# A change to a kernel

A Trainium2 kernel in raw Bass. Each change is traced through the code before it is run; then its result is given, and at the end why.

## The inputs

From the reference program:

~~~python
kernel_name = 'mk_seq_postln_d2_jaxref_r8_7c21d0'
~~~

The reference program's inputs, by name, type and shape:

~~~text
L0_attn_x: float32 [4, 1024, 128]
L0_attn_Wq: float32 [128, 128]
L0_attn_Wk: float32 [128, 128]
L0_attn_Wv: float32 [128, 128]
L0_attn_Wo: float32 [128, 128]
L0_ffn_router_W: float32 [128, 8]
L0_ffn_router_b: float32 [8]
L0_ffn_ln_g: float32 [8, 128]
L0_ffn_ln_b: float32 [8, 128]
L0_ffn_W1: float32 [8, 128, 512]
L0_ffn_b1: float32 [8, 512]
L0_ffn_W2: float32 [8, 512, 128]
L0_ffn_b2: float32 [8, 128]
L1_attn_Wq: float32 [128, 128]
L1_attn_Wk: float32 [128, 128]
L1_attn_Wv: float32 [128, 128]
L1_attn_Wbeta: float32 [128, 16]
L1_attn_b_beta: float32 [16]
L1_attn_Wo: float32 [128, 128]
L1_attn_b_o: float32 [128]
L1_attn_ln_g: float32 [128]
L1_attn_ln_b: float32 [128]
L1_ffn_norm1_w: float32 [128]
L1_ffn_norm2_w: float32 [128]
L1_ffn_wq: float32 [128, 128]
L1_ffn_wk: float32 [128, 128]
L1_ffn_wv: float32 [128, 128]
L1_ffn_wo: float32 [128, 128]
L1_ffn_router_w: float32 [128, 8]
L1_ffn_sh_gate: float32 [128, 256]
L1_ffn_sh_up: float32 [128, 256]
L1_ffn_sh_down: float32 [256, 128]
L1_ffn_e_gate: float32 [8, 128, 256]
L1_ffn_e_up: float32 [8, 128, 256]
L1_ffn_e_down: float32 [8, 256, 128]
~~~

## The kernel

This version passes the check below. Parts that the changes do not touch are left out, as marked.

~~~python
from contextlib import ExitStack
import concourse.bass as bass
from concourse import mybir
F32 = mybir.dt.float32
BF16 = mybir.dt.bfloat16
ALU = mybir.AluOpType
ACT = mybir.ActivationFunctionType
AX = mybir.AxisListType
P = 128
B, T = 4, 1024
NT = T // P
H, HD = 16, 8
G = 4
UPB = H // G
NU = B * UPB
HALF = 512
CH = B * T // HALF
CT = HALF // P
E = 8
BANKS = 4
PARTS = 3
KROWS = PARTS * PARTS * HD
KMAX = 96
SCALE = float(HD) ** -0.5
MASKED = -1.0e30
LN_EPS = 1e-05
RMS_EPS = 1e-06
FULL = [[(0, 0, HALF, ()), (HALF, HALF, HALF, ())] for _ in range(NT)]
def banded_segments():
    out = [[(0, 0, HALF, ((P, HALF - P, "row0", P),)), (HALF, HALF, HALF, ((0, HALF, "row0", HALF),))],
           [(0, 0, 3 * P, ((0, P, "first", 0), (2 * P, P, "first", 2 * P)))]]
    for r in range(2, NT):
        n = (min(r + 2, NT) - (r - 1)) * P
        masks = ((0, P, "band", 0), (2 * P, P, "band", 2 * P))
        out.append([(0, (r - 1) * P, n, masks[:n // P - 1]), (n, 0, 1, ())])
    return out
BANDED = banded_segments()
class Chain:
    def __init__(self, engine, semaphore, base=0):
        self.engine, self.semaphore, self.base, self.k = engine, semaphore, base, 0
    def mark(self, instruction):
        self.k += 1
        instruction.then_inc(self.semaphore, 1)
    def settle(self):
        self.engine.wait_ge(self.semaphore, self.base + self.k)
    def do(self, instruction):
        self.mark(instruction)
        self.settle()
def apart(engine, passed):
    engine.sem_inc(passed, 1)
def new_semaphore(nc, M, name):
    handle = nc.alloc_semaphore(name)
    M["semaphores"].append(handle)
    return handle
def clear_semaphores(nc, M):
    nc.clear_and_free_semaphores(M["semaphores"])
    nc.all_engine_barrier()
# ... lines 58 to 64 stand in the diff
    apart(dve, passed)
# ... lines 66 to 79 stand in the diff
    return last
def make_rstd(pool, chain, rstd, src, tmp, minus_half, scale, eps, stats_ready, rstd_ready, occasion, passed):
    pool.wait_ge(stats_ready, occasion + 1)
    apart(pool, passed)
    chain.do(pool.tensor_scalar(tmp, src, scale, eps, ALU.mult, ALU.add))
    pool.tensor_tensor(rstd, tmp, minus_half, ALU.pow).then_inc(rstd_ready, 1)
def setup(nc, A, M):
    with ExitStack() as ctx:
        sem = lambda name: new_semaphore(nc, M, "su_" + name)
        sb = lambda name, shape, dt=F32: ctx.enter_context(nc.sbuf_tensor("su_" + name, shape, dt))
        pt = ctx.enter_context(nc.psum_tensor("su_pt", [P, 8, HALF], F32))
        flip = sb("flip", [P, 5, P])
        wo_nat = sb("wo_nat", [P, P])
        wo_sp = sb("wo_sp", [P, UPB, G, 32])
        qvT = sb("qvT", [P, 2, P])
        group = sb("group", [P, P])
        wbeta = sb("wbeta", [P, H])
        rows = sb("rows", [P, P])
        weights_in, consts, masks, placed = sem("weights_in"), sem("consts"), sem("masks"), sem("placed")
        spread, flipped, kept, folded = sem("spread"), sem("flipped"), sem("kept"), sem("folded")
        pool_chain = sem("pool_chain")
        block = ctx.enter_context(nc.Block())
        NB1 = E * (A["L0_ffn_b1"].shape[1] // P)
        loads = [(flip[:, n, :], A[k][:, :]) for n, k in enumerate(
            ["L0_attn_Wq", "L0_attn_Wk", "L0_attn_Wv", "L1_attn_Wq", "L1_attn_Wv"])]
        loads += [(wo_nat[:], A["L0_attn_Wo"]), (wbeta[:], A["L1_attn_Wbeta"])]
        loads += [(M["w1d"][:, 1, :], A["L1_attn_Wk"]), (M["w1d"][:, 4, :], A["L1_attn_Wo"])]
        loads += [(M["w1a"][:, n, :], A[k]) for n, k in enumerate(["L1_ffn_wq", "L1_ffn_wk", "L1_ffn_wv"])]
        row = lambda k: A[k].unsqueeze(0).broadcast_to([P, P])
        loads += [(M["bo"][:], row("L1_attn_b_o")), (M["lng"][:], row("L1_attn_ln_g")),
                  (M["lnb"][:], row("L1_attn_ln_b"))]
        loads += [(M["norm"][:, 0:1], A["L1_ffn_norm1_w"].unsqueeze(1)),
                  (M["norm"][:, 1:2], A["L1_ffn_norm2_w"].unsqueeze(1))]
        loads += [(M["rw"][:, 0, :], A["L0_ffn_router_W"]), (M["rw"][:, 1, :], A["L1_ffn_router_w"]),
                  (M["rb"][:], A["L0_ffn_router_b"].unsqueeze(0).broadcast_to([P, E]))]
        bb = A["L1_attn_b_beta"].unsqueeze(1).broadcast_to([H, HD])
        NLOAD = len(loads) + 1
        @block.sync
        def _(sp):
            for dst, src in loads:
                sp.dma_start(dst, src).then_inc(weights_in, 16)
            sp.dma_start(M["bbeta"][:], bb).then_inc(weights_in, 16)
            sp.wait_ge(consts, 3)
            sp.dma_start(rows[0:E, :], A["L0_ffn_ln_g"]).then_inc(placed, 16)
            sp.dma_start(rows[E:2 * E, :], A["L0_ffn_ln_b"]).then_inc(placed, 16)
            sp.dma_start(rows[2 * E:2 * E + NB1, :],
                         A["L0_ffn_b1"].rearrange("e (f p) -> (e f) p", p=P)).then_inc(placed, 16)
            wo = A["L1_ffn_wo"].rearrange("(g j d) n -> j d g n", j=G, d=HD)
            for j in range(G):
                sp.dma_start(M["wop1"][32 * j:32 * j + HD, :, :], wo[j]).then_inc(placed, 16)
            sp.wait_ge(placed, 16 * (G + 3))
        @block.gpsimd
        def _(pool):
            ch = Chain(pool, pool_chain)
# ... lines 134 to 137 left out
            for t in (M["identF"], M["identB"], M["row0"], M["first"], M["band"], M["before"]):
# ... lines 139 to 141 left out
            for t in (M["identF"], M["identB"]):
# ... lines 143 to 148 left out
            ch.do(pool.affine_select(out=g3, in_=g3, compare_op=ALU.is_ge, fill=0.0, base=0,
                                     pattern=[[-HD, H], [0, HD]], channel_multiplier=1))
            ch.do(pool.affine_select(out=g3, in_=g3, compare_op=ALU.is_ge, fill=0.0, base=HD - 1,
# ... lines 152 to 182 left out
        def _(pe):
# ... lines 184 to 186 left out
            for n in range(3):
                pe.transpose(pt[:, 0, n * P:(n + 1) * P], flip[:, n, :], M["identF"][:])
            for n in range(2):
                pe.transpose(pt[:, 1, n * P:(n + 1) * P], flip[:, 3 + n, :], M["identF"][:])
            for g in range(UPB):
                last = pe.transpose(pt[:, 2, g * P:(g + 1) * P], wo_sp[:, g].rearrange("p j c -> p (j c)"),
                                    M["identF"][:])
# ... lines 194 to 196 left out
            pe.transpose(pt[:, 3, 2 * P:3 * P], rows[:], M["identF"][:])
# ... lines 198 to 200 left out
def read_x(nc, A, M):
    with ExitStack() as ctx:
        sem = lambda name: new_semaphore(nc, M, "rx_" + name)
        xb = ctx.enter_context(nc.sbuf_tensor("rx_xb", [P, NT, P], F32))
        pt = ctx.enter_context(nc.psum_tensor("rx_pt", [P, NT, P], F32))
# ... lines 206 to 209 left out
        def _(sp):
            sp.dma_start(xb[:], x[0]).then_inc(x_in, 16)
            with sp.Fori(1, B) as b:
                sp.wait_ge(taken, b)
                sp.wait_ge(flipped, b)
                apart(sp, M["passed"])
                sp.dma_start(xb[:], x[b]).then_inc(x_in, 16)
        @block.vector
        def _(dve):
            with dve.Fori(0, B) as b:
# ... lines 220 to 222 left out
        def _(pe):
            with pe.Fori(0, B) as b:
                pe.wait_ge(x_in, 16 * b + 16)
                pe.wait_ge(freed, b + 1)
                for t in range(NT):
                    last = pe.transpose(pt[:, t, :], xb[:, t, :], M["identF"][:])
                last.then_inc(flipped, 1)
        @block.scalar
        def _(act):
            act.sem_inc(freed, 1)
            with act.Fori(0, B) as b:
                act.wait_ge(flipped, b + 1)
                act.activation(M["XT"][:, b, :], pt[:].rearrange("p t c -> p (t c)"), ACT.Copy).then_inc(freed, 1)
def project_qkv(nc, M, name, src, w):
    with ExitStack() as ctx:
        sem = lambda n: new_semaphore(nc, M, f"{name}_{n}")
        sb = lambda n, shape, dt=F32: ctx.enter_context(nc.sbuf_tensor(f"{name}_{n}", shape, dt))
        ps = lambda n: ctx.enter_context(nc.psum_tensor(f"{name}_{n}", [P, T], F32))
# ... lines 241 to 246 left out
        projected, first, second, third = sem("projected"), sem("first"), sem("second"), sem("third")
# ... lines 248 to 256 left out
        def _(pe):
            with pe.Fori(0, B) as b:
                for n in range(2):
                    pe.wait_ge(rest1, 2 * b + n + 1)
                    for half in range(2):
                        c = slice(half * HALF, (half + 1) * HALF)
                        last = pe.matmul(prod[n][:, c], w[:, n, :], src[:, b, c], start=True, stop=True)
                    last.then_inc(projected, 1)
                pe.wait_ge(v_kept, b + 1)
                for half in range(2):
                    c = slice(half * HALF, (half + 1) * HALF)
                    last = pe.matmul(pv[:, c], w[:, 2, :], src[:, b, c], start=True, stop=True)
# ... lines 269 to 271 left out
                for t in range(NT):
                    c = slice(t * P, (t + 1) * P)
                    last = pe.transpose(pvt[:, c], vT[:, c], M["identF"][:])
                last.then_inc(v_flipped, 1)
        @block.scalar
        def _(act):
            act.sem_inc(v_kept, 1)
            with act.Fori(0, B) as b:
                for n in range(2):
                    act.wait_ge(projected, 2 * b + n + 1)
# ... lines 282 to 290 left out
        def _(dve):
            dve.sem_inc(rest1, 2)
            dve.sem_inc(v_stored, 1)
            dve.sem_inc(third, 1)
            with dve.Fori(0, B) as b:
# ... lines 296 to 311 left out
        def _(sp):
            sp.sem_inc(parts_out, 1)
            sp.sem_inc(v_flipped, 1)
            with sp.Fori(0, B) as b:
                for n in range(2):
                    sp.wait_ge(third, 2 * b + n + 2)
                    apart(sp, M["passed"])
# ... lines 319 to 323 left out
                apart(sp, M["passed"])
                sp.dma_start(M["v9"].rearrange("(b g) p t j d -> b p g (t j d)", g=UPB)[b],
                             v9[:].rearrange("p g t j d -> p g (t j d)")).then_inc(v_out, 16)
            sp.wait_ge(parts_out, 32 * UPB * B + 1)
            sp.wait_ge(v_out, 16 * B + 16)
def attend(nc, M, name, segments):
    with ExitStack() as ctx:
        sem = lambda n: new_semaphore(nc, M, f"{name}_{n}")
        sb = lambda n, shape, dt=F32: ctx.enter_context(nc.sbuf_tensor(f"{name}_{n}", shape, dt))
# ... lines 333 to 341 left out
        warm = sb("warm", [P, 2])
# ... lines 343 to 371 left out
        def scores(pe, dst, left, right, j, r, segs, at):
            for c0, t0, n, masks in segs:
                c = c0 - at
                last = pe.matmul(dst[:, c:c + n], left[:, j, r * P:(r + 1) * P], right[:, j, t0:t0 + n],
                                 start=True, stop=not masks, skip_group_check=True)
                for m, (first, cols, mask, m0) in enumerate(masks):
                    last = pe.matmul(dst[:, c + first:c + first + cols], M["identB"][:], M[mask][:, m0:m0 + cols],
# ... lines 379 to 388 left out
        def flip_max(pe, buf, n, parity):
            pe.wait_ge(one_free, n + 2)
            pe.transpose(one[parity][:, 0:P], negmax[buf][:], M["identF"][:]).then_inc(one_ready, 2)
# ... lines 392 to 412 left out
        def pe_unit(pe, i, m):
# ... lines 414 to 428 left out
            step = 0
            for item in range(ITEMS):
# ... lines 431 to 433 left out
                for n_piece, (c0, n, segs) in enumerate(pieces(r)):
                    pe.wait_ge(prob_ready, STEPS * u + step + 1)
                    last = scores(pe, st[:, step % 2, :], K[buf], Q[buf], j, r, segs, c0)
                    last.then_inc(st_ready, 1)
                    step += 1
# ... lines 439 to 459 left out
        def _(pe):
# ... lines 461 to 469 left out
            with pe.Fori(0, LOOPS) as i:
# ... lines 471 to 478 left out
        def _(act):
            act.activation(warm[:], M["norm"][:], ACT.Exp)
            act.sem_inc(prob_ready, 2)
            act.sem_inc(o_kept, 2)
            def exponentials(u, item):
                r, j = divmod(item, G)
                step = G * sum(wide[:r]) + j * wide[r]
                if j == 0:
                    act.wait_ge(prob_free, u * NT + r + 1)
                for c0, n, _ in pieces(r):
                    act.wait_ge(st_ready, u * STEPS + step + 1)
                    act.activation(prob[:, r % 2, j, c0:c0 + n], st[:, step % 2, 0:n], ACT.Exp,
                                   scale=SCALE).then_inc(prob_ready, 1)
                    step += 1
            def keep(u, n):
                if n == 0:
                    act.wait_ge(o_half, u + 1)
                else:
                    act.wait_ge(prob_free, u * NT + NT + 2)
                c = slice(0, HALF) if halved == (n == 0) else slice(HALF, T)
                act.activation(M["OT"][:, u, c], o[:, c], ACT.Copy).then_inc(o_kept, 1)
# ... lines 500 to 502 left out
            with act.Fori(0, NU - 1) as u:
                for item in range(START, ITEMS):
                    exponentials(u, item)
                for item in range(START):
                    exponentials(u + 1, item)
                    if item == START - 3:
                        keep(u, 0)
                keep(u, 1)
            for item in range(START, ITEMS):
                exponentials(NU - 1, item)
            for n in range(2):
                keep(NU - 1, n)
        @block.vector
        def _(dve):
# ... lines 517 to 519 left out
            dve.sem_inc(one_free, 2)
# ... lines 521 to 527 left out
            def split_max(v, n):
                chain = Chain(dve, split_chain, v * 3)
                dve.wait_ge(one_ready, n + 2)
                m = one[0][0:32, 0:P]
                chain.do(dve.tensor_copy(mparts[:, 0, :], m))
                chain.do(dve.tensor_tensor(mrest[:], m, mparts[:, 0, :], ALU.subtract))
                dve.sem_inc(one_free, 2)
                chain.do(dve.tensor_copy(mparts[:, 1, :], mrest[:]))
# ... lines 536 to 538 left out
            with dve.Fori(0, NU // NBUF) as i:
# ... lines 540 to 545 left out
        def _(pool):
# ... lines 547 to 553 left out
            pool.sem_inc(prob_free, 2)
            pool.wait_ge(inverted, 1)
            pool.memset(recip[:], 1.0).then_inc(inverted, 1)
            with pool.Fori(0, NU) as u:
                pool.wait_ge(o_kept, 2 * u + 4)
                apart(pool, M["passed"])
# ... lines 560 to 565 left out
                apart(pool, M["passed"])
# ... lines 567 to 569 left out
                apart(pool, M["passed"])
# ... lines 571 to 574 left out
                apart(pool, M["passed"])
                pool.tensor_tensor(M["OT"][:, u, :], M["OT"][:, u, :], recip[:], ALU.mult).then_inc(o_done, 1)
                pool.wait_ge(o_done, u + 1)
        @block.sync
        def _(sp):
            sp.wait_ge(clean_pool, 2 * NBUF + 1)
            def load(v, s):
                for i in range(PARTS):
                    for j in range(PARTS):
                        rows = slice((PARTS * i + j) * HD, (PARTS * i + j + 1) * HD)
                        sp.dma_start(Q[s][rows], qparts[v, i]).then_inc(qk_in[s], 16)
                        sp.dma_start(K[s][rows], kparts[v, j]).then_inc(qk_in[s], 16)
                sp.dma_start(Q[s][KROWS:KROWS + PARTS],
                             zero3[:].unsqueeze(1).broadcast_to([PARTS, G, T])).then_inc(qk_in[s], 16)
                sp.dma_start(vu[s][:], M["v9"][v]).then_inc(v_in[s], 16)
            def send_max(v, s):
                sp.wait_ge(max_split, v + 1)
                for i in range(PARTS):
                    row = Q[s][KROWS + i:KROWS + i + 1].rearrange("o h (r a) -> o (h r) a", a=P)
                    sp.dma_start(row, mparts[:, i, :]).then_inc(max_in, 16)
            for v in range(NBUF):
                load(v, v)
            send_max(0, 0)
            with sp.Fori(0, NU // NBUF - 1) as i:
                for s in range(NBUF):
                    send_max(i * NBUF + s + 1, (s + 1) % NBUF)
                    sp.wait_ge(prob_free, i * (NBUF * NT) + (s + 1) * NT + 2)
                    apart(sp, M["passed"])
                    load(i * NBUF + NBUF + s, s)
            u = NU - 1 - NBUF
            send_max(u + 1, (u + 1) % NBUF)
            sp.wait_ge(prob_free, (u + 1) * NT + 2)
            load(NU - 1, (NU - 1) % NBUF)
            for v in range(u + 2, NU):
                send_max(v, v % NBUF)
def project_out(nc, M, name, wop, last_layer, W):
    with ExitStack() as ctx:
        sem = lambda n: new_semaphore(nc, M, f"{name}_{n}")
        sb = lambda n, shape, dt=F32: ctx.enter_context(nc.sbuf_tensor(f"{name}_{n}", shape, dt))
        ps = lambda n: ctx.enter_context(nc.psum_tensor(f"{name}_{n}", [P, T], F32))
        pp, pt, px, ph = ps("pp"), ps("pt"), ps("px"), ps("ph")
        aT = sb("aT", [P, T])
        y, xn, hn = (sb(n, [P, NT, P]) for n in ("y", "xn", "hn"))
        stats, mv = sb("stats", [P, NT, 6]), sb("mv", [P, NT, 2])
        ms, tmp, rstd = sb("ms", [P, NT]), sb("tmp", [P, NT]), sb("rstd", [P, NT])
        projected, a_kept, flipped, y_made = sem("projected"), sem("a_kept"), sem("flipped"), sem("y_made")
        stats_ready, rstd_ready, chain_d, chain_p = sem("stats_ready"), sem("rstd_ready"), sem("cd"), sem("cp")
        x_ready, h_ready, x_flipped, h_flipped = sem("x_ready"), sem("h_ready"), sem("x_flipped"), sem("h_flipped")
        xt_kept, ht_kept, x_stored = sem("xt_kept"), sem("ht_kept"), sem("x_stored")
        block = ctx.enter_context(nc.Block())
        halves = [slice(0, HALF), slice(HALF, T)]
        @block.sync
        def _(sp):
            for dst, src in W["loads"]:
# ... lines 629 to 667 stand in the diff
                act.wait_ge(h_flipped, b + 1)
                if last_layer:
# ... lines 670 to 675 stand in the diff
            PER = 3 if last_layer else 4
            with dve.Fori(0, B) as b:
                ch = Chain(dve, chain_d, b * PER)
                dve.wait_ge(flipped, b + 2)
                ptt = pt[:].rearrange("p (t c) -> p t c", c=P)
                dve.tensor_tensor(y[:], ptt, M["X"][:, b], ALU.add).then_inc(y_made, 1)
                dve.wait_ge(y_made, b + 2)
                if last_layer:
                    dve.wait_ge(ht_kept, b + 1)
                    ch.do(rms_normalise(dve, ch, hn, y, xn[:], ms[:], rstd, NT, stats_ready, rstd_ready, b))
                    dve.sem_inc(h_ready, 1)
                    ch.do(dve.tensor_tensor(M["X"][:, b], M["X"][:, b], y[:], ALU.add))
                else:
                    dve.wait_ge(xt_kept, b + 1)
                    dve.wait_ge(x_stored, b + 1)
                    ch.do(normalise(dve, ch, xn, y, stats, mv, rstd, NT, stats_ready, rstd_ready, b * 2, M["passed"]))
                    dve.sem_inc(x_ready, 1)
                    dve.wait_ge(ht_kept, b + 1)
                    ch.do(normalise(dve, ch, hn, xn, stats, mv, rstd, NT, stats_ready, rstd_ready, b * 2 + 1, M["passed"]))
                    dve.sem_inc(h_ready, 1)
                assert ch.k == PER
        @block.gpsimd
        def _(pool):
            pool.sem_inc(x_stored, 1)
            with pool.Fori(0, B) as b:
                if last_layer:
                    make_rstd(pool, Chain(pool, chain_p, b), rstd[:], ms[:], tmp[:], M["minus_half"][:, 0:NT],
                              1.0 / P, RMS_EPS, stats_ready, rstd_ready, b, M["passed"])
                else:
                    for n in range(2):
                        make_rstd(pool, Chain(pool, chain_p, b * 2 + n), rstd[:], mv[:, :, 1], tmp[:],
                                  M["minus_half"][:, 0:NT], 1.0, LN_EPS, stats_ready, rstd_ready, b * 2 + n, M["passed"])
                        if n == 0:
                            pool.wait_ge(x_ready, b + 1)
                            apart(pool, M["passed"])
                            pool.tensor_copy(M["X"][:, b], xn[:]).then_inc(x_stored, 1)
def route(nc, M, name, src, layer):
    TT = B * NT
    with ExitStack() as ctx:
        sem = lambda n: new_semaphore(nc, M, f"{name}_{n}")
        sb = lambda n, shape, dt=F32: ctx.enter_context(nc.sbuf_tensor(f"{name}_{n}", shape, dt))
        xs = sb("xs", [P, T])
        logits, expd, prob = sb("logits", [P, TT, E]), sb("expd", [P, TT, E]), sb("prob", [P, TT, E])
        cmp1, cmp2 = sb("cmp1", [P, TT, E, E]), sb("cmp2", [P, TT, E, E])
        top, total, inv = sb("top", [P, TT]), sb("total", [P, TT]), sb("inv", [P, TT])
        rank = sb("rank", [P, TT, E])
        pl = ctx.enter_context(nc.psum_tensor(f"{name}_pl", [P, HALF], F32))
        staged, judged, kept, chain_d, shifted, exped = (sem("staged"), sem("judged"), sem("kept"),
                                                         sem("cd"), sem("shifted"), sem("exped"))
        block = ctx.enter_context(nc.Block())
        @block.scalar
        def _(act):
            act.sem_inc(judged, 1)
            with act.Fori(0, B) as b:
                act.wait_ge(judged, b + 1)
                act.activation(xs[:], src[:, b, :], ACT.Copy).then_inc(staged, 1)
# ... lines 732 to 735 left out
        def _(pe):
            with pe.Fori(0, B) as b:
# ... lines 738 to 744 left out
        def _(dve):
            dve.sem_inc(kept, 1)
            lb = logits[:].rearrange("p (b t) e -> p b t e", b=B)
            with dve.Fori(0, B) as b:
                dve.wait_ge(judged, b + 2)
                dve.tensor_copy(lb[:, b], pl[:, 0:NT * E].rearrange("p (t e) -> p t e", e=E)).then_inc(kept, 1)
            dve.wait_ge(kept, B + 1)
            ch = Chain(dve, chain_d)
            if layer == 0:
                ch.do(dve.tensor_tensor(logits[:], logits[:], M["rb"][:].unsqueeze(1).broadcast_to([P, TT, E]),
                                        ALU.add))
            def shift(src):
                ch.do(dve.tensor_reduce(top[:], src[:], AX.X, ALU.max))
                dve.tensor_tensor(expd[:], src[:], bc_free(top[:], E), ALU.subtract).then_inc(shifted, 1)
            def divide(dst):
                ch.do(dve.tensor_reduce(total[:], expd[:], AX.X, ALU.add))
                ch.do(dve.reciprocal(inv[:], total[:]))
                ch.do(dve.tensor_tensor(dst, expd[:], bc_free(inv[:], E), ALU.mult))
# ... lines 763 to 772 left out
            ch.do(dve.tensor_tensor(cmp2[:], other, own, ALU.is_equal))
            ch.do(dve.tensor_tensor(cmp2[:], cmp2[:], M["before"][:].unsqueeze(1).broadcast_to([P, TT, E, E]),
                                    ALU.mult))
            ch.do(dve.tensor_tensor(cmp1[:], cmp1[:], cmp2[:], ALU.add))
            ch.do(dve.tensor_reduce(rank[:], cmp1[:], AX.X, ALU.add))
            ch.do(dve.tensor_scalar(rank[:], rank[:], 2.0, None, ALU.is_lt))
            dve.wait_ge(exped, 1 + layer)
            ch.do(dve.tensor_tensor(expd[:], expd[:], rank[:], ALU.mult))
            divide(M["gates"][:])
            ch.do(dve.tensor_reduce(M["gate_sum"][:], M["gates"][:], AX.X, ALU.add))
def expert_weights(nc, A, M, ctx, layer):
    F = A["L0_ffn_W1"].shape[2] if layer == 0 else A["L1_ffn_e_gate"].shape[2]
    NE = E if layer == 0 else E + 1
    FB = F // P
    sb = lambda n, shape: ctx.enter_context(nc.sbuf_tensor(f"moe{layer}_{n}", shape, F32))
# ... lines 788 to 803 left out
def experts(nc, A, M, name, layer, W, out):
    up, down, w_in, NE, FB = W["up"], W["down"], W["w_in"], W["NE"], W["FB"]
    NB = 2 if layer == 0 else 3
    assert NE % NB == 0
    with ExitStack() as ctx:
        sem = lambda n: new_semaphore(nc, M, f"{name}_{n}")
        sb = lambda n, shape, dt=F32: ctx.enter_context(nc.sbuf_tensor(f"{name}_{n}", shape, dt))
        ps = lambda n, shape: ctx.enter_context(nc.psum_tensor(f"{name}_{n}", shape, F32))
# ... lines 812 to 814 left out
        acc, y, xn = sb("acc", [P, CT, P]), sb("y", [P, CT, P]), sb("xn", [P, CT, P])
        stats, mv = sb("stats", [P, CT, 6]), sb("mv", [P, CT, 2])
        tmp, rstd = sb("tmp", [P, CT]), sb("rstd", [P, CT])
        pa = ps("pa", [P, BANKS, HALF])
        py = [ps(f"py{i}", [P, CT, P]) for i in range(NB)]
        if layer == 0:
# ... lines 821 to 825 left out
            pg, px = ps("pg", [P, CT, P]), ps("px", [P, CT, P])
        else:
            silu = sb("silu", [P, FB, HALF])
        warm = sb("warm", [P, 2])
        b2_in, clean, g_staged, g_flipped, g_kept, bias_ready = (sem("b2_in"), sem("clean"), sem("g_staged"),
                                                                 sem("g_flipped"), sem("g_kept"), sem("bias_ready"))
        h_ready, a_ready, a_free, u_free, y_ready, y_free = (sem("h_ready"), sem("a_ready"), sem("a_free"),
                                                             sem("u_free"), sem("y_ready"), sem("y_free"))
        stats_ready, rstd_ready, chain_d, chain_p = sem("stats_ready"), sem("rstd_ready"), sem("cd"), sem("cp")
        x_ready, x_flipped, xt_kept, x_stored = sem("x_ready"), sem("x_flipped"), sem("xt_kept"), sem("x_stored")
# ... lines 836 to 844 left out
        def _(sp):
# ... lines 846 to 850 left out
            else:
                with sp.Fori(0, CH) as c:
                    sp.wait_ge(x_ready, c + 1)
                    apart(sp, M["passed"])
                    sp.dma_start(out_v[c], xn[:]).then_inc(x_stored, 16)
                sp.wait_ge(x_stored, 16 * CH + 16)
        @block.gpsimd
        def _(pool):
# ... lines 859 to 861 left out
            pool.sem_inc(x_stored, 16)
            with pool.Fori(0, CH) as c:
                make_rstd(pool, Chain(pool, chain_p, c), rstd[:], mv[:, :, 1], tmp[:], M["minus_half"][:, 0:CT],
                          1.0, LN_EPS, stats_ready, rstd_ready, c, M["passed"])
                if layer == 0:
                    pool.wait_ge(x_ready, c + 1)
                    apart(pool, M["passed"])
                    pool.tensor_copy(X[:, c], xn[:]).then_inc(x_stored, 16)
        FREED = FB if layer == 1 else BANKS
        @block.tensor
        def _(pe):
            pe.sem_inc(a_ready, BANKS + 1)
            pe.sem_inc(y_ready, NB)
# ... lines 875 to 877 left out
            def rise(c, e):
                if layer == 0:
                    pe.wait_ge(h_ready, c * NE + e + 1)
# ... lines 881 to 898 left out
            def flip_x(c):
                pe.wait_ge(x_ready, c + 1)
                pe.wait_ge(xt_kept, c + 1)
                for t in range(CT):
                    last = pe.transpose(px[:, t, :], xn[:, t, :], M["identF"][:])
                last.then_inc(x_flipped, 1)
            def chunk(c, first, final):
                for e in range(NE):
                    if layer == 0 and e == 0:
                        pe.wait_ge(g_staged, c * 2 + 2)
                        pe.transpose(pg[:, 0, :], gch[:], M["identF"][:]).then_inc(g_flipped, 1)
# ... lines 910 to 919 left out
                    if layer == 0 and e == 1 and not first:
                        flip_x(c - 1)
            rise(0, 0)
            chunk(0, True, False)
            with pe.Fori(1, CH - 1) as c:
                chunk(c, False, False)
            chunk(CH - 1, False, True)
            if layer == 0:
                flip_x(CH - 1)
        @block.scalar
        def _(act):
            act.activation(warm[:], M["norm"][:], ACT.Gelu if layer == 0 else ACT.Silu)
            act.sem_inc(a_free, FREED)
            act.sem_inc(xt_kept, 1)
            def keep_x(c):
                act.wait_ge(x_flipped, c + 1)
                act.activation(XT[:, c], px[:].rearrange("p t d -> p (t d)"), ACT.Copy).then_inc(xt_kept, 1)
# ... lines 937 to 954 left out
            with act.Fori(1, CH) as c:
# ... lines 956 to 959 left out
        def _(dve):
            dve.sem_inc(y_free, NB)
            if layer == 1:
                dve.sem_inc(u_free, FB)
            dve.wait_ge(clean, 2 - layer)
            PER = NE + (3 if layer == 0 else 2)
            def feed(c, e):
                dve.wait_ge(a_ready, c * (NE * BANKS) + e * BANKS + 1)
                dve.tensor_scalar(h[:, e % 2, :], HT[:, c], lng[:, e:e + 1], lnb[:, e:e + 1],
                                  ALU.mult, ALU.add).then_inc(h_ready, 1)
            def gate_up(c, e):
                dve.wait_ge(y_ready, c * NE + e + 1)
                for f in range(FB):
                    dve.wait_ge(a_ready, c * (NE * BANKS) + e * BANKS + FB + f + 2 + BANKS)
                    dve.wait_ge(a_free, c * (NE * FB) + e * FB + FB + f + 1)
                    dve.tensor_tensor(hidden[:, e % NB, f, :], silu[:, f, :], pa[:, FB + f, :],
                                      ALU.mult).then_inc(u_free, 1)
            def add(c, e, ch):
                dve.wait_ge(y_ready, c * NE + e + 1 + NB)
                for t in range(CT):
                    g = gch[:, t * E + e:t * E + e + 1]
                    if layer == 1 and e == 0:
                        last = dve.tensor_scalar(acc[:, t, :], py[0][:, t, :], g, None, ALU.mult)
                    elif e < E:
                        last = dve.scalar_tensor_tensor(acc[:, t, :], py[e % NB][:, t, :], g, acc[:, t, :],
                                                        ALU.mult, ALU.add)
                if e == E:
                    last = dve.tensor_tensor(acc[:], acc[:], py[e % NB][:], ALU.add)
                ch.do(last)
                dve.sem_inc(y_free, 1)
            def stage_gates(c):
                dve.tensor_copy(gsc[:], gate_sum[:, c]).then_inc(g_staged, 1)
                dve.tensor_copy(gch[:, 0:CT * E].rearrange("p (t e) -> p t e", e=E),
                                gates[:, c]).then_inc(g_staged, 1)
            def chunk(c, final):
                ch = Chain(dve, chain_d, c * PER)
                dve.wait_ge(g_staged, c * 2 + 2)
                for e in range(NE):
                    if layer == 0 and e + 2 < NE:
                        feed(c, e + 2)
                    elif layer == 0 and not final:
                        feed(c + 1, e + 2 - NE)
                    if layer == 0 and e == 1:
                        dve.wait_ge(bias_ready, c + 1)
                        for t in range(CT):
                            last = dve.scalar_tensor_tensor(acc[:, t, :], X[:, c, t, :], gsc[:, t:t + 1],
                                                            pg[:, t, :], ALU.mult, ALU.add)
                        ch.do(last)
                    if layer == 1 and e:
                        gate_up(c, e)
                    if e:
                        add(c, e - 1, ch)
                if layer == 1 and not final:
                    gate_up(c + 1, 0)
                add(c, NE - 1, ch)
                if not final:
                    stage_gates(c + 1)
                ch.do(dve.tensor_tensor(y[:], acc[:], X[:, c], ALU.add))
                if layer == 0:
                    dve.wait_ge(xt_kept, c + 1)
                dve.wait_ge(x_stored, c * 16 + 16)
                normalise(dve, ch, xn, y, stats, mv, rstd, CT, stats_ready, rstd_ready, c, M["passed"]).then_inc(x_ready, 1)
                assert ch.k == PER
            stage_gates(0)
            if layer == 0:
                feed(0, 0)
                feed(0, 1)
            else:
                gate_up(0, 0)
            with dve.Fori(0, CH - 1) as c:
                chunk(c, False)
            chunk(CH - 1, True)
def scan_layer(nc, M, name):
    with ExitStack() as ctx:
        sem = lambda n: new_semaphore(nc, M, f"{name}_{n}")
        sb = lambda n, shape, dt=F32: ctx.enter_context(nc.sbuf_tensor(f"{name}_{n}", shape, dt))
        pw = [ctx.enter_context(nc.psum_tensor(f"{name}_pw{i}", [P, T], F32)) for i in range(4)]
# ... lines 1037 to 1043 stand in the diff
                                                                    sem("ht_kept"), sem("x_ready"), sem("x_stored"))
        stats_ready, rstd_ready, chain_d, chain_p = sem("stats_ready"), sem("rstd_ready"), sem("cd"), sem("cp")
        block = ctx.enter_context(nc.Block())
        pout, ph = pw[0], pw[1]
# ... lines 1048 to 1079 stand in the diff
            with pool.Fori(0, B) as b:
                bo = M["bo"][:].unsqueeze(1).broadcast_to([P, NT, P])
                pool.wait_ge(y_made, b + 1)
                apart(pool, M["passed"])
                pool.tensor_tensor(xb[:], M["X"][:, b], bo, ALU.add).then_inc(xb_ready, 1)
                for n in range(SETS):
                    rms = n == SETS - 1
                    if rms:
                        pool.wait_ge(x_ready, b + 1)
                        apart(pool, M["passed"])
                        pool.tensor_copy(M["X"][:, b], xn[:]).then_inc(x_stored, 1)
                    make_rstd(pool, Chain(pool, chain_p, b * SETS + n), rstd[:], ms[:] if rms else mv[:, :, 1],
                              tmp[:], M["minus_half"][:, 0:NT], 1.0 / P if rms else 1.0,
                              RMS_EPS if rms else LN_EPS, stats_ready, rstd_ready, b * SETS + n, M["passed"])
# ... lines 1094 to 1125 stand in the diff
        shapes = dict(
            X=[P, B, NT, P], OT=[P, NU, T], HT=[P, B, T],
            w0a=[P, 3, P], wop0=[P, UPB, P], w1d=[P, 5, P], w1a=[P, 3, P], wop1=[P, UPB, P],
            identF=[P, P], bo=[P, P], lng=[P, P], lnb=[P, P], norm=[P, 2], bbeta=[P, 1],
            rw=[P, 2, E], rb=[P, E], before=[P, E, E], minus_half=[P, NT], cols=[P, 2 * E + E * BANKS], gates=[P, TT, E], gate_sum=[P, TT])
        M = {k: ctx.enter_context(nc.sbuf_tensor(k, v, F32)) for k, v in shapes.items()}
        for k, n in (("identB", P), ("row0", T), ("first", 3 * P), ("band", 3 * P)):
            M[k] = ctx.enter_context(nc.sbuf_tensor(k, [P, n], BF16))
        M["XT"] = M["OT"][:, 0:B, :]
        M["v9"] = nc.dram_tensor("v9", [NU, P, NT, G, HD + 1], F32, kind="Internal").ap()
        M["parts"] = nc.dram_tensor("parts", [2, B, UPB, PARTS, 32, T], BF16, kind="Internal").ap()
        M["rsum"] = nc.dram_tensor("rsum", [NU, G, T], F32, kind="Internal").ap()
        M["passed"] = nc.alloc_semaphore("passed")
        M["semaphores"] = []
        setup(nc, A, M)
        read_x(nc, A, M)
        for layer, src, w, wop, segments in ((0, "XT", "w0a", "wop0", BANDED), (1, "HT", "w1a", "wop1", FULL)):
            if layer == 1:
                scan_layer(nc, M, "scan")
                if stop == 4: break
            project_qkv(nc, M, f"qkv{layer}", M[src], M[w])
            attend(nc, M, f"att{layer}", segments)
            with ExitStack() as held:
                W = expert_weights(nc, A, M, held, layer)
                project_out(nc, M, f"out{layer}", M[wop], layer == 1, W)
                if stop in (2,) and layer==0: break
                if stop in (5,) and layer==1: break
                route(nc, M, f"route{layer}", M["XT"] if layer == 0 else M["HT"], layer)
                experts(nc, A, M, f"moe{layer}", layer, W, out)
                if stop in (3,) and layer==0: break
            if layer == 0:
                clear_semaphores(nc, M)
        if stop < 90:
            dump(nc, M, out)
def dump(nc, M, out):
    with nc.semaphore("dd") as dd, nc.Block() as block:
        @block.sync
        def _(sp):
            for b in range(B):
                sp.dma_start(out[b].rearrange("(t p) d -> p t d", p=P), M["X"][:, b]).then_inc(dd, 16)
            sp.wait_ge(dd, 16 * B)
_INS = ['L0_attn_x', 'L0_attn_Wq', 'L0_attn_Wk', 'L0_attn_Wv', 'L0_attn_Wo', 'L0_ffn_router_W', 'L0_ffn_router_b',
        'L0_ffn_ln_g', 'L0_ffn_ln_b', 'L0_ffn_W1', 'L0_ffn_b1', 'L0_ffn_W2', 'L0_ffn_b2', 'L1_attn_Wq',
        'L1_attn_Wk', 'L1_attn_Wv', 'L1_attn_Wbeta', 'L1_attn_b_beta', 'L1_attn_Wo', 'L1_attn_b_o',
        'L1_attn_ln_g', 'L1_attn_ln_b', 'L1_ffn_norm1_w', 'L1_ffn_norm2_w', 'L1_ffn_wq', 'L1_ffn_wk',
        'L1_ffn_wv', 'L1_ffn_wo', 'L1_ffn_router_w', 'L1_ffn_sh_gate', 'L1_ffn_sh_up', 'L1_ffn_sh_down',
        'L1_ffn_e_gate', 'L1_ffn_e_up', 'L1_ffn_e_down']
def kernel(**inputs):
    import numpy as _np
# ... lines 1175 to 1179 left out
    for name in _INS:
        a = _np.ascontiguousarray(inputs[name])
        arrays[f"in_{name}"] = a
        args[name] = nc.dram_tensor(f"in_{name}", a.shape, _mybir.dt.from_np(a.dtype), kind="ExternalInput").ap()
    out = nc.dram_tensor("out_0", (B, T, P), _mybir.dt.float32, kind="ExternalOutput").ap()
# ... lines 1185 to 1187 left out
~~~

## The check

Each version is built for the chip and then run in the instruction-level simulator with its race detector on. The run must end, and the outputs must be finite and agree with the reference within bounds. A version can fail by a data race, a semaphore race, a deadlock, NaN or inf, wrong values, a read of memory that it has not written, or a refusal by the build. The simulator fills memory that was never written with NaN and refuses most reads of bytes that still belong to an earlier tile.

## Change 1, to the kernel above

~~~diff
--- before.py
+++ after.py
@@ -58,7 +58,8 @@
     M["semaphores"] = []
 def bc_free(ap, n):
     return ap.unsqueeze(len(ap.shape)).broadcast_to(list(ap.shape) + [n])
-def normalise(dve, chain, dst, src, stats, mv, rstd, tiles, stats_ready, rstd_ready, occasion, passed):
+def normalise(dve, chain, dst, src, stats, mv, rstd, tiles, stats_ready, rstd_ready, occasion, passed,
+              meanwhile=None):
     for t in range(tiles):
         last = dve.bn_stats(stats[:, t, :], src[:, t, :])
     chain.do(last)
@@ -66,14 +67,19 @@
     for t in range(tiles):
         last = dve.bn_aggr(mv[:, t, :], stats[:, t, :])
     last.then_inc(stats_ready, 1)
+    if meanwhile:
+        meanwhile()
     dve.wait_ge(rstd_ready, occasion + 1)
     for t in range(tiles):
         last = dve.tensor_scalar(dst[:, t, :], src[:, t, :], mv[:, t, 0:1], rstd[:, t:t + 1],
                                  ALU.subtract, ALU.mult)
     return last
-def rms_normalise(dve, chain, dst, src, square, ms, rstd, tiles, stats_ready, rstd_ready, occasion):
+def rms_normalise(dve, chain, dst, src, square, ms, rstd, tiles, stats_ready, rstd_ready, occasion,
+                  meanwhile=None):
     chain.do(dve.tensor_tensor(square, src[:], src[:], ALU.mult))
     dve.tensor_reduce(ms, square, AX.X, ALU.add).then_inc(stats_ready, 1)
+    if meanwhile:
+        meanwhile()
     dve.wait_ge(rstd_ready, occasion + 1)
     for t in range(tiles):
         last = dve.tensor_scalar(dst[:, t, :], src[:, t, :], rstd[:, t:t + 1], None, ALU.mult)
@@ -629,39 +635,53 @@
                 sp.dma_start(dst, src).then_inc(W["w_in"], 16)
         @block.tensor
         def _(pe):
-            with pe.Fori(0, B) as b:
+            def project(b):
                 pe.wait_ge(a_kept, b + 1)
                 for c in halves:
                     for g in range(UPB):
                         last = pe.matmul(pp[:, c], wop[:, g, :], M["OT"][:, b * UPB + g, c],
                                          start=g == 0, stop=g == UPB - 1)
                 last.then_inc(projected, 1)
+            def flip_a(b):
                 pe.wait_ge(a_kept, b + 2)
                 pe.wait_ge(y_made, b + 1)
                 for t in range(NT):
                     last = pe.transpose(pt[:, t * P:(t + 1) * P], aT[:, t * P:(t + 1) * P], M["identF"][:])
                 last.then_inc(flipped, 1)
-                if not last_layer:
-                    pe.wait_ge(x_ready, b + 1)
-                    pe.wait_ge(xt_kept, b + 1)
-                    for t in range(NT):
-                        last = pe.transpose(px[:, t * P:(t + 1) * P], xn[:, t, :], M["identF"][:])
-                    last.then_inc(x_flipped, 1)
+            def flip_x(b):
+                pe.wait_ge(x_ready, b + 1)
+                pe.wait_ge(xt_kept, b + 1)
+                for t in range(NT):
+                    last = pe.transpose(px[:, t * P:(t + 1) * P], xn[:, t, :], M["identF"][:])
+                last.then_inc(x_flipped, 1)
+            def flip_h(b):
                 pe.wait_ge(h_ready, b + 1)
                 pe.wait_ge(ht_kept, b + 1)
                 for t in range(NT):
                     last = pe.transpose(ph[:, t * P:(t + 1) * P], hn[:, t, :], M["identF"][:])
                 last.then_inc(h_flipped, 1)
+            project(0)
+            flip_a(0)
+            with pe.Fori(1, B) as b:
+                project(b)
+                if not last_layer:
+                    flip_x(b - 1)
+                flip_a(b)
+                flip_h(b - 1)
+            if not last_layer:
+                flip_x(B - 1)
+            flip_h(B - 1)
         @block.scalar
         def _(act):
             act.sem_inc(a_kept, 1)
             act.sem_inc(xt_kept, 1)
             act.sem_inc(ht_kept, 1)
             act.sem_inc(flipped, 1)
-            with act.Fori(0, B) as b:
+            def keep_a(b):
                 act.wait_ge(projected, b + 1)
                 act.wait_ge(flipped, b + 1)
                 act.activation(aT[:], pp[:], ACT.Copy).then_inc(a_kept, 1)
+            def keep_xh(b):
                 if not last_layer:
                     act.wait_ge(x_flipped, b + 1)
                     act.activation(M["XT"][:, b, :], px[:], ACT.Copy).then_inc(xt_kept, 1)
@@ -670,6 +690,11 @@
                     act.activation(M["HT"][:, b, :], ph[:], ACT.Copy, scale=M["norm"][:, 1:2]).then_inc(ht_kept, 1)
                 else:
                     act.activation(M["HT"][:, b, :], ph[:], ACT.Copy).then_inc(ht_kept, 1)
+            keep_a(0)
+            with act.Fori(1, B) as b:
+                keep_a(b)
+                keep_xh(b - 1)
+            keep_xh(B - 1)
         @block.vector
         def _(dve):
             dve.sem_inc(y_made, 1)
@@ -1037,7 +1062,7 @@
         k, beta, kv, state, o = sb("k", [P, T]), sb("beta", [P, T]), sb("kv", [P, T]), sb("state", [P, T]), sb("o", [P, T])
         xb, y, z, xn, hn = (sb(n, [P, NT, P]) for n in ("xb", "y", "z", "xn", "hn"))
         stats, mv = sb("stats", [P, NT, 6]), sb("mv", [P, NT, 2])
-        ms, tmp, rstd = sb("ms", [P, NT]), sb("tmp", [P, NT]), sb("rstd", [P, NT])
+        ms, tmp, rstd, warm = sb("ms", [P, NT]), sb("tmp", [P, NT]), sb("rstd", [P, NT]), sb("warm", [P, 2])
         projected, evacuated, o_ready, out_ready, y_made = (sem("projected"), sem("evacuated"), sem("o_ready"),
                                                             sem("out_ready"), sem("y_made"))
         xb_ready, h_ready, h_flipped, ht_kept, x_ready, x_stored = (sem("xb_ready"), sem("h_ready"), sem("h_flipped"),
@@ -1048,32 +1073,53 @@
         SETS = 3
         @block.tensor
         def _(pe):
-            with pe.Fori(0, B) as b:
+            def project(b):
                 pe.wait_ge(ht_kept, b + 1)
+                pe.wait_ge(o_ready, b + 1)
                 for n in (1, 2, 3, 0):
+                    if n == 0:
+                        pe.wait_ge(y_made, b + 1)
                     for half in range(2):
                         c = slice(half * HALF, (half + 1) * HALF)
                         last = pe.matmul(pw[n][:, c], M["w1d"][:, n, :], M["XT"][:, b, c], start=True, stop=True)
                     last.then_inc(projected, 1)
-                pe.wait_ge(o_ready, b + 1)
+            def project_out(b):
+                pe.wait_ge(o_ready, b + 2)
                 for t in range(NT):
                     last = pe.matmul(pout[:, t * P:(t + 1) * P], o[:, t * P:(t + 1) * P], M["w1d"][:, 4, :],
                                      start=True, stop=True)
                 last.then_inc(out_ready, 1)
+            def flip_h(b, keys):
                 pe.wait_ge(h_ready, b + 1)
+                pe.wait_ge(evacuated, keys)
                 for t in range(NT):
                     last = pe.transpose(ph[:, t * P:(t + 1) * P], hn[:, t, :], M["identF"][:])
                 last.then_inc(h_flipped, 1)
+            project(0)
+            with pe.Fori(0, B - 1) as b:
+                project_out(b)
+                project(b + 1)
+                flip_h(b, b * 2 + 3)
+            project_out(B - 1)
+            flip_h(B - 1, 2 * B)
         @block.scalar
         def _(act):
-            act.sem_inc(ht_kept, 1)
-            with act.Fori(0, B) as b:
+            act.activation(warm[:], M["norm"][:], ACT.Sigmoid)
+            act.sem_inc(ht_kept, 2)
+            def keep(b):
                 act.wait_ge(projected, b * 4 + 1)
+                act.wait_ge(o_ready, b + 1)
                 act.activation(k[:], pw[1][:], ACT.Copy).then_inc(evacuated, 1)
                 act.wait_ge(projected, b * 4 + 3)
                 act.activation(beta[:], pw[3][:], ACT.Sigmoid, bias=M["bbeta"][:, 0:1]).then_inc(evacuated, 1)
+            def keep_h(b):
                 act.wait_ge(h_flipped, b + 1)
                 act.activation(M["HT"][:, b, :], ph[:], ACT.Copy, scale=M["norm"][:, 0:1]).then_inc(ht_kept, 1)
+            keep(0)
+            with act.Fori(0, B - 1) as b:
+                keep(b + 1)
+                keep_h(b)
+            keep_h(B - 1)
         @block.gpsimd
         def _(pool):
             pool.sem_inc(x_stored, 1)
@@ -1094,32 +1140,46 @@
         @block.vector
         def _(dve):
             dve.sem_inc(y_made, 1)
-            PER = 9
-            with dve.Fori(0, B) as b:
-                ch = Chain(dve, chain_d, b * PER)
-                dve.wait_ge(evacuated, b * 2 + 1)
-                dve.wait_ge(projected, b * 4 + 2)
-                ch.do(dve.tensor_tensor(kv[:], k[:], pw[2][:], ALU.mult))
-                dve.wait_ge(evacuated, b * 2 + 2)
-                ch.do(dve.tensor_tensor_scan(state[:], beta[:], kv[:], 0.0, ALU.mult, ALU.add))
-                dve.wait_ge(projected, b * 4 + 4)
-                dve.tensor_tensor(o[:], state[:], pw[0][:], ALU.mult).then_inc(o_ready, 1)
+            dve.sem_inc(o_ready, 1)
+            OWN, SCAN = 7, 2
+            def scan_steps(b, ch):
+                def inputs():
+                    dve.wait_ge(evacuated, b * 2 + 1)
+                    dve.wait_ge(projected, b * 4 + 2)
+                    ch.do(dve.tensor_tensor(kv[:], k[:], pw[2][:], ALU.mult))
+                def recur():
+                    dve.wait_ge(evacuated, b * 2 + 2)
+                    ch.do(dve.tensor_tensor_scan(state[:], beta[:], kv[:], 0.0, ALU.mult, ALU.add))
+                def outputs():
+                    dve.wait_ge(projected, b * 4 + 4)
+                    dve.tensor_tensor(o[:], state[:], pw[0][:], ALU.mult).then_inc(o_ready, 1)
+                return inputs, recur, outputs
+            def norms(b, ch, pauses):
                 dve.wait_ge(out_ready, b + 1)
                 dve.wait_ge(xb_ready, b + 1)
                 dve.tensor_tensor(y[:], pout[:].rearrange("p (t d) -> p t d", d=P), xb[:], ALU.add).then_inc(y_made, 1)
                 dve.wait_ge(y_made, b + 2)
-                ch.do(normalise(dve, ch, z, y, stats, mv, rstd, NT, stats_ready, rstd_ready, b * SETS, M["passed"]))
+                ch.do(normalise(dve, ch, z, y, stats, mv, rstd, NT, stats_ready, rstd_ready, b * SETS, M["passed"],
+                                pauses[0]))
                 wide = lambda m: m[:].unsqueeze(1).broadcast_to([P, NT, P])
                 ch.do(dve.tensor_tensor(z[:], z[:], wide(M["lng"]), ALU.mult))
                 ch.do(dve.tensor_tensor(z[:], z[:], wide(M["lnb"]), ALU.add))
                 ch.do(dve.tensor_tensor(z[:], z[:], M["X"][:, b], ALU.add))
                 dve.wait_ge(x_stored, b + 1)
-                dve.wait_ge(ht_kept, b + 1)
-                normalise(dve, ch, xn, z, stats, mv, rstd, NT, stats_ready, rstd_ready, b * SETS + 1, M["passed"]).then_inc(x_ready, 1)
+                dve.wait_ge(ht_kept, b + 2)
+                normalise(dve, ch, xn, z, stats, mv, rstd, NT, stats_ready, rstd_ready, b * SETS + 1, M["passed"],
+                          pauses[1]).then_inc(x_ready, 1)
                 dve.wait_ge(x_ready, b + 1)
                 rms_normalise(dve, ch, hn, xn, z[:], ms[:], rstd, NT, stats_ready, rstd_ready,
-                              b * SETS + 2).then_inc(h_ready, 1)
-                assert ch.k == PER, ch.k
+                              b * SETS + 2, pauses[2]).then_inc(h_ready, 1)
+            ch = Chain(dve, chain_d)
+            for step in scan_steps(0, ch):
+                step()
+            with dve.Fori(0, B - 1) as b:
+                ch = Chain(dve, chain_d, SCAN + b * (OWN + SCAN))
+                norms(b, ch, scan_steps(b + 1, ch))
+                assert ch.k == OWN + SCAN, ch.k
+            norms(B - 1, Chain(dve, chain_d, SCAN + (B - 1) * (OWN + SCAN)), (None, None, None))
 def build(nc, A, out, stop=99):
     TT = B * NT
     with ExitStack() as ctx:
~~~

### Trace

**Step 1. The diff in order.**
- `normalise` and `rms_normalise` take an optional `meanwhile`, called between the increment of `stats_ready` and the wait on `rstd_ready`.
- `project_out`, PE: one loop becomes `project`, `flip_a`, `flip_x`, `flip_h`, with x and h one batch late. Buffers pp, pt, px, ph, aT, xn, hn.
- `project_out`, Activation: `keep_a(b)` now precedes `keep_xh(b-1)`. It writes aT, XT (an alias of OT 0..3) and HT.
- `scan_layer`: new `warm` [P,2].
- `scan_layer`, PE: `project(b+1)` runs between `project_out(b)` and `flip_h(b)`. pw[0] doubles as pout and pw[1] as ph.
- `scan_layer`, Activation: a Sigmoid warm-up, `ht_kept` starts at 2, `keep(b+1)` comes before `keep_h(b)`.
- `scan_layer`, DVE: `o_ready` starts at 1, and the scan steps of b+1 run in the pauses of norms b.

**Step 2. PSUM in `project_out`.** Four [P,T] F32 tensors take 2 banks each, 8 in all.
- pp: `project(b)` waits `a_kept >= b+1`. With the starting 1, that is after `keep_a(b-1)` read pp.
- pt: `flip_a(b)` waits `y_made >= b+1`, so y(b-1) has been read out.
- px and ph: `xt_kept` and `ht_kept >= b+1` mean that copy b-1 is done.

Each tensor is free before PE rewrites it.

**Step 3. SBUF in `project_out`.** aT is rewritten by `keep_a(b)` only after `flipped >= b+1`, which is `flip_a(b-1)`. xn(b) waits `xt_kept >= b+1` and hn(b) waits `ht_kept >= b+1` on DVE, so the late transposes have read them.

Can the XT alias destroy OT? `keep_xh(0)` writes OT[0]. `project(0)` reads OT[0..3], and Activation passed `projected >= 2` in `keep_a(1)` before that write. `project(1)` reads OT[4..7], and XT never reaches past 3. The alias closes on that wait.

**Step 4. Progress in `project_out`, layer 0.**
- First trip: `project(0)`, `keep_a(0)`, `flip_a(0)` (flipped 2), y(0) (y_made 2), xn(0), hn(0).
- PE b=1: `project(1)` needs a_kept 2. `flip_x(0)` needs x_ready 1 and xt_kept 1. `flip_a(1)` needs a_kept 3 from `keep_a(1)`, which needs projected 2 and flipped 2, both there. `flip_h(0)` needs h_ready 1.
- DVE b=1 needs flipped 3, xt_kept 2 and ht_kept 2. Activation supplies the last two in `keep_xh(0)`, after `flip_x(0)` and `flip_h(0)`, neither of which needs DVE b=1.
- b=2 repeats this one higher, and the tail runs `flip_x(3)`, `flip_h(3)`, `keep_xh(3)`. For the last layer the x parts drop out on every engine alike.

No cycle forms.

**Step 5. `scan_layer`, semaphore counts.** `projected` rises four times per batch in the order n = 1, 2, 3, 0. The waits 4b+1 (k), 4b+2 (pw[2]), 4b+3 (beta) and 4b+4 (pw[0]) match. `evacuated` rises twice: k(b) gives 2b+1 and beta(b) gives 2b+2. `flip_h(b, b*2+3)` therefore waits for k(b+1), and the final 2*B = 8 is beta(3).

**Step 6. pw[1], shared by keys and ph.** `project(b+1)` writes it after `ht_kept >= b+2`. With the start of 2, that is `keep_h(b-1)`. It also waits `o_ready >= b+2`, so o(b) is done, and o(b) stands behind DVE's waits for k(b) and beta(b). `flip_h(b)` overwrites pw[1] only after k(b+1) has been copied. For b=0: project(1) needs ht_kept 2 (initial) and o_ready 2, then flip_h(0) needs evacuated 3. For project(3): ht_kept 4 is keep_h(1). No two engines share these banks at once.

**Step 7. pw[0], shared by queries and pout.** `project_out(b)` waits `o_ready >= b+2`, so o(b) has read the queries. `project(b+1)` waits `y_made >= b+2` before n=0, so y(b) has read pout. Next, `outputs(b+1)` reads it, and `project_out(b+1)` waits for that. pw[2] and pw[3] are guarded by `o_ready >= b+2` at the head of `project(b+1)`.

**Step 8. SBUF in the scan.**
- k and beta for b+1: Activation waits `o_ready >= b+2`, after DVE's product and scan of b.
- o(b+1): DVE has passed `out_ready >= b+1`, so PE has read o(b).
- state(b+1) overwrites what o(b) read. The same DVE queue does not by itself order this overwrite after o(b) is complete, but o(b) raises o_ready, PE waits for it, and DVE waits for out_ready. That chain orders the two.
- hn(b) waits for `ht_kept >= b+2`, which is keep_h(b-1) and so flip_h(b-1).
- rstd: can Pool overwrite it for batch b+1 while hn(b) reads it? The hn(b) write is not settled on DVE. DVE's next norms wait for `out_ready >= b+2`, PE reaches `project_out(b+1)` only after `flip_h(b)` waited `h_ready >= b+1`, and stats_ready comes later still. Closed.
- z(b+1) follows the rstd_ready and x_ready waits of b. mv and ms are covered by the same handshakes.

The pause operations touch only kv, state and o, none of which Pool or the norms use.

**Step 9. Chain counts.** The prologue makes 2. Each `norms` makes 1 (stats), 1 (z), 3 (gain, bias, residual), 1 (stats), 1 (square) = 7, plus 2 from the pauses = 9. The bases are 2, 11, 20 and, for the last, 2+27 = 29. The assert `ch.k == OWN + SCAN` holds, and both users share one `ch`, so each settle waits for the right total.

**Step 10. Progress in the scan.** DVE norms(0) takes out_ready 1, makes y(0) (y_made 2), then `inputs(1)` needs evacuated 3 and projected 6. PE has ht_kept 2 and o_ready 2; Activation has o_ready 2. `recur` needs evacuated 4; `outputs` needs projected 8, whose n=0 needs only y_made 2. hn(0) gives h_ready 1, then `flip_h(0)` and `keep_h(0)` give ht_kept 3. norms(1) needs out_ready 2, after flip_h(0), and ht_kept 3. `project(2)` needs ht_kept 3. The last trip is norms(2) with scan 3, and norms(3) has no pauses and needs ht_kept 5 from keep_h(2). Pool's order is unchanged: stats_ready is raised before any pause, so it never waits on one. No cycle.

**Step 11. Legality.** `warm` adds 8 bytes per partition and is written whole from M["norm"], loaded in setup. Every DVE instruction has at most one PSUM input. The [P,T] SBUF inputs all start at partition 0, so the two-quadrant hang does not arise. `SCAN + b * (OWN + SCAN)` is an integer plus a loop expression, the small unknown. Indices b-1 and b+1 stay in 0..3.

**Step 12. Weighing.** Every reused bank and buffer has a wait counting the right batch, and the arithmetic is unchanged. The riskiest access is `flip_h(b)` writing pw[1] after `project(b+1)` filled it with keys; `pe.wait_ge(evacuated, keys)` with keys = 2b+3 closes it. The forecast is a pass.

Verdict before the run: it passes the check (chance of passing: 91 in 100).

### Result

The version passed the check.

## Why change 1 passed

A near version deadlocked:

~~~text
DeadlockException: Deadlock detected!
simulate(): machine quiescent with 5 timeline(s) still parked — deadlock:
  Core 0: PE waits for ACT, ACT waits for PE.
  The program has branches, so an instruction said to be still to come may never run.
  Core 0: PE is stuck at I-6902 (EventSemaphore, just before kernel.py:1084): scan_ht_kept (Sem109) is 1 and must be >= 2. ACT I-6997 (Activation, kernel.py:1117) would add 1, but comes 5 instructions after I-6983, where ACT is stuck; 1 more instruction would add to it.
[cut]
~~~

From that version to this one:

~~~diff
--- before.py
+++ after.py
@@ -1106,5 +1106,5 @@
         def _(act):
             act.activation(warm[:], M["norm"][:], ACT.Sigmoid)
-            act.sem_inc(ht_kept, 1)
+            act.sem_inc(ht_kept, 2)
             def keep(b):
                 act.wait_ge(projected, b * 4 + 1)
@@ -1167,5 +1167,5 @@
                 ch.do(dve.tensor_tensor(z[:], z[:], M["X"][:, b], ALU.add))
                 dve.wait_ge(x_stored, b + 1)
-                dve.wait_ge(ht_kept, b + 1)
+                dve.wait_ge(ht_kept, b + 2)
                 normalise(dve, ch, xn, z, stats, mv, rstd, NT, stats_ready, rstd_ready, b * SETS + 1, M["passed"],
                           pauses[1]).then_inc(x_ready, 1)
~~~

The place most likely to break is the loop of keys and h through `pw[1]`. PE issues `project(b + 1)` before `flip_h(b)`, and Activation issues `keep(b + 1)` before `keep_h(b)`. `project(b + 1)` opens with `ht_kept >= b + 2`, so the first trip needs 2 while no `keep_h` has run. `act.sem_inc(ht_kept, 2)` supplies it.

The near version started at 1. Its message has PE with `scan_ht_kept` at 1 and needing 2. The increment is ACT I-6997, five instructions after I-6983 where ACT is stuck, likely the `projected` wait of `keep(1)`, which only `project(1)` can meet. The rule comes from the code: the starting count must cover every wait that the first real increment stands behind.

Starting at 2 loses no protection. `keep_h(b-1)` raises the count to b+2, which `project(b + 1)` awaits before overwriting `pw[1]`. DVE's wait moved to `b + 2` and names the same copy before `hn(b)` is written. In the other direction, `pe.wait_ge(evacuated, keys)` with 2b+3 makes `flip_h(b)` follow the copy of k(b+1). In `pw[0]`, `o_ready >= b+2` lets pout follow the queries' reader, and `y_made` before n=0 lets the next queries follow y(b).

On a chip. No chip run of this version is shown, and a pass in the simulator leaves that open.

The trace in hindsight. The forecast was right. Steps 6 and 10 decided it: project(1) finds `ht_kept` at 2, and ph and keys alternate under counted waits. Step 8 says "The pause operations touch only kv, state and o". They also read k, beta, pw[2] and pw[0]; its own earlier lines and steps 6 and 7 cover those. Step 10 says of Pool that "stats_ready is raised before any pause, so it never waits on one". That is false. Each of the three `stats_ready` increments of a batch comes before its own pause, but the second comes after `pauses[0]`, and both the third and the `x_ready` that Pool awaits come after `pauses[1]`. Pool does wait behind the pauses. No cycle follows, because `scan_steps(b + 1)` waits, apart from DVE's own chain, only on `evacuated` and `projected`, and behind these `project(b + 1)` and `keep(b + 1)` need only `ht_kept >= b+2`, `o_ready >= b+2` and `y_made >= b+2`, all of which are reached without anything that Pool does after y(b). The other counts hold on recount: chain bases 2, 11, 20, 29, seven own steps plus two, `ht_kept` 5 for norms(3). The result settles step 11's doubt over the loop expression used as a chain base. No step rested on left-out lines.

To carry over. When a loop is pipelined so that a consumer's copy runs one trip later, recount the semaphore's starting value for the first early wait, then move every other wait on it so that it still names the same copy.
